# Two LSTM layers, linear attention between them, and a feed-forward block

A Trainium2 kernel in raw Bass, and a series of changes to it. Each change is traced through the code, then its result is given.

The kernel runs two LSTM layers one time step at a time, in halves of `CH` steps, and `STEPS` steps make one trip of the `Fori` loops. PE adds bias, input products and recurrent products into PSUM banks (`gbank`, `ibank`, `bankV`, `fbank`), ACT applies the gate functions, and DVE updates the cell state and forms `ring`, `h_hi` and `h_lo` for the next step. Attention products run beside the steps of the first layer and the opening steps of the second, and the feed-forward block runs beside the steps of the second, mostly in `bankU` and `bankY`, while `fill` issues dummy matmuls. Bias values of the gates in `SEEDED` for the next half are copied by ACT from `seeds` into the gate banks. Ordering between engines is by explicit semaphore counts, raised with `then_inc` or `sem_inc` and awaited with `wait_ge`.

## The inputs

The reference program's inputs, by name, type and shape:

~~~text
x: float32 [16, 128, 128]
cond_1024: float32 [16, 128]
L0_cond_Wx: float32 [128, 512]
L0_cond_Wh: float32 [128, 512]
L0_cond_b: float32 [512]
L0_attn_W_theta: float32 [32, 128]
L0_attn_W_phi: float32 [32, 128]
L0_attn_W_g: float32 [128, 128]
L0_cond2_Wx: float32 [128, 512]
L0_cond2_Wh: float32 [128, 512]
L0_cond2_b: float32 [512]
L0_ffn_W1: float32 [128, 512]
L0_ffn_b1: float32 [512]
L0_ffn_W2: float32 [512, 128]
L0_ffn_b2: float32 [128]
~~~

## The kernel

This version passes the check below. Parts that the changes do not touch are left out, as marked.

~~~python
import math
from contextlib import ExitStack
import concourse.bass as bass
from concourse import mybir
def build(nc, x, cond, l1_wx, l1_wh, l1_b, w_theta, w_phi, w_g,
          l2_wx, l2_wh, l2_b, f_w1, f_b1, f_w2, f_b2, out):
    f32 = mybir.dt.float32
    bf16 = mybir.dt.bfloat16
    f16 = mybir.dt.float16
    ALU = mybir.AluOpType
    ACT = mybir.ActivationFunctionType
    NB, T, D = x.shape
    H = D
    LAT = w_theta.shape[0]
    P = 128
    CH = P // NB
    NCH = T // CH
    ITER = NCH // 2
    STEPS = 2 * CH
    NJ = f_w1.shape[1] // P
    FILL1 = [0, 4, 1, 2, 1, 4, 2, 4]
    FILL2 = [2, 2, 1, 2, 2, 2, 3, 3]
    GI, GF, GO, GG = range(4)
    SEEDED = [GG, GI, GO]
    SC_OUT = 1.0 / math.sqrt(D)
    Z_UNIT = 2.0 ** 10
    W_LOW, W_HIGH = 2.0 ** 8, 2.0 ** 18
    i32 = mybir.dt.int32
    EXPONENT = 0x7F800000
    ctx = ExitStack()
    with ctx:
        def sb(name, shape, dt=f32):
            return ctx.enter_context(nc.sbuf_tensor(name, shape, dt))
        def ps(name):
            return ctx.enter_context(nc.psum_tensor(name, [P, 512], f32))
        def sem(name):
            return ctx.enter_context(nc.semaphore(name))
# ... lines 38 to 102 left out
        def shared_cols(p, g):
            if g == GO:
                return bankV[:, (2 + p) * P:(3 + p) * P]
            return (gbank if g == GG else ibank)[:, p * P:(p + 1) * P]
# ... lines 107 to 172 left out
        block = ctx.enter_context(nc.Block())
        def gate_cols(g):
            return slice(g * H, (g + 1) * H)
        x_ctb = x.rearrange("b (c t) d -> c t b d", t=CH)
        out_tb = out.rearrange("b (c t) d -> c t b d", t=CH)
        def h_unit(layer):
            return scale[layer][:, 0:1]
        def w_unit(layer):
            return scale[layer][:, 1:2]
        def h_back(layer):
            return scale[layer][:, 2:3]
        def pair_back(layer):
            return scale[layer][:, 3:4]
        def part(layer, which, g):
            return wh_parts[layer][:, which, gate_cols(g)]
        def rest_of_first(g):
            nc.vector.scalar_tensor_tensor(out=part(0, 1, g), in0=wh[0][:, gate_cols(g)], scalar=w_unit(0),
                                           in1=part(0, 0, g), op0=ALU.mult, op1=ALU.subtract
                                           ).then_inc(parts_ready[0], 1)
        PARTS = [2 + 3, 3 + 2]
        SCALED = 10
        SET2 = 1 + 2 + 1
        def at(eng, value):
            return value if isinstance(value, int) else eng.snap(value)
        @block.sync
        def _(sp):
            sp.dma_start(x_rows[:, 0, :], x_ctb[0]).then_inc(rows_loaded[0], 16)
            sp.dma_start(cond_rows[:], cond).then_inc(cond_loaded, 16)
            sp.wait_ge(bias1_cleared, 1)
            sp.dma_start(bias[0][0:1, :], l1_b.unsqueeze(0)).then_inc(bias1_loaded, 16)
            sp.dma_start(x_rows[:, 1, :], x_ctb[1]).then_inc(rows_loaded[1], 16)
            sp.sem_inc(rows_moved[0], 32)
            sp.sem_inc(rows_moved[1], 16)
            def move_rows(c, slot):
                sp.wait_ge(rows_kept, c + 3 + (c == NCH - 1))
                sp.dma_start(rows_t[c * CH:(c + 1) * CH, :, :], rows[:, slot, :]).then_inc(rows_moved[slot], 16)
# ... lines 209 to 228 left out
            def store(c, slot, count):
                sp.wait_ge(y_copied, count + 1)
                sp.dma_start(out_tb[c], y_sb[:, slot, :]).then_inc(y_stored[slot], 16)
# ... lines 232 to 248 left out
        def _(pool):
            nc.gpsimd.memset(ident[:], 0.0).then_inc(ident_ready, 1)
            pool.wait_ge(ident_ready, 1)
            nc.gpsimd.affine_select(out=ident[:], in_=ident[:], compare_op=ALU.not_equal, fill=1.0, base=0,
                                    pattern=[[-1, P]], channel_multiplier=1).then_inc(ident_ready, 1)
            nc.gpsimd.memset(wtp[:], 0.0).then_inc(wtp_cleared, 1)
# ... lines 255 to 257 left out
            pool.dma_start(wg_rows[:], w_g).then_inc(attn_w_loaded, 16)
            nc.gpsimd.memset(bias[1][:], 0.0).then_inc(bias2_cleared, 1)
            pool.wait_ge(bias2_cleared, 1)
            pool.dma_start(bias[1][0:1, :], l2_b.unsqueeze(0)).then_inc(weights2_loaded, 16)
            pool.dma_start(wx[1][:], l2_wx).then_inc(weights2_loaded, 16)
            pool.dma_start(wh[1][:], l2_wh).then_inc(wh2_loaded, 16)
            pool.dma_start(w1[:], f_w1).then_inc(weights2_loaded, 16)
            pool.dma_start(w2[:], f_w2.rearrange("(j p) d -> p j d", p=P)).then_inc(weights2_loaded, 16)
            pool.dma_start(b1[:], f_b1.rearrange("(j p) -> p j", p=P),
                           allow_slow_non_contiguous=True).then_inc(weights2_loaded, 16)
            pool.dma_start(b2[:], f_b2.unsqueeze(0).broadcast_to([P, D])).then_inc(weights2_loaded, 16)
            nc.gpsimd.memset(x2T[:, NCH, :], 0.0).then_inc(set2_ready, 1)
            nc.gpsimd.memset(rows[:, 0, :], 0.0).then_inc(rows_cleared, 1)
        UP_BANKS = [bankU, cell, gbank, fbank[0]]
        @block.tensor
        def _(pe):
            def gate_out(p, g):
                return fbank[p][:, 0:P] if g == GF else shared_cols(p, g)
            def step_out(p, t, g):
                return gate_out(p, g)[:, NB * t:NB * t + NB]
            def bias_gate(layer, p, g, start=False):
                return nc.tensor.matmul(gate_out(p, g), bias[layer][:, gate_cols(g)], ones[:],
                                        start=start or g == GF, stop=False, skip_group_check=True)
            def project_gate(layer, p, g, tile):
                return nc.tensor.matmul(gate_out(p, g), wx[layer][:, gate_cols(g)], tile,
                                        start=False, stop=False, skip_group_check=True)
            warm_four = warm_w[:].unsqueeze(1).broadcast_to([P, 4, P])
            warm_three = warm_w[:].unsqueeze(1).broadcast_to([P, 3, P])
            def keep_warm(n):
                for k in range(n):
                    nc.tensor.matmul(fbank[k % 2][:, :], warm_w[:], warm_four, start=True, stop=True)
            def fill(p, n):
                for _ in range(n):
                    nc.tensor.matmul(fbank[1 - p][:, P:4 * P], warm_w[:], warm_three, start=False, stop=True,
                                     skip_group_check=True)
            def initial(layer, g):
                return nc.tensor.matmul(step_out(0, 0, g), wh[layer][:, gate_cols(g)], h0[:], start=False,
                                        stop=True, skip_group_check=True)
            def top_product(layer, out, made=2):
                pe.wait_ge(scale_made[layer], made)
                nc.tensor.matmul(out, ones[:], w_diag[:], start=True, stop=True).then_inc(top_ready[layer], 1)
            def step(layer, s, count, o_parts=None, after_seeds={}):
                p, t = s // CH, s % CH
                def passes(h, g, parts):
                    if h is h_hi and 0 in parts and g in after_seeds:
                        pe.wait_ge(seeded, after_seeds[g])
                    for part in parts:
                        last = nc.tensor.matmul(step_out(p, t, g), wh_parts[layer][:, part, gate_cols(g)],
                                                h[:, (s - 1) % STEPS, :],
                                                start=False, stop=True, skip_group_check=True)
                    return last
                pe.wait_ge(h_ready[layer], count)
                nc.tensor.matmul(step_out(p, t, GF), whf[layer][:], ring[:, (s - 1) % STEPS, :],
                                 start=False, stop=True, skip_group_check=True).then_inc(f_ready[layer], 1)
                pe.wait_ge(hi_ready[layer], count)
                passes(h_hi, GG, (0, 1))
                passes(h_hi, GI, (0,))
                pe.wait_ge(lo_ready[layer], count)
                passes(h_lo, GG, (0, 1)).then_inc(g_ready[layer], 1)
                passes(h_hi, GI, (1,))
                passes(h_lo, GI, (0, 1)).then_inc(i_ready[layer], 1)
                if o_parts:
                    pe.wait_ge(parts_ready[layer], o_parts)
                passes(h_hi, GO, (0, 1))
                passes(h_lo, GO, (0, 1)).then_inc(o_ready[layer], 1)
            first_two = hist[:, 0:2, :].rearrange("p c n -> p (c n)")
            pe.wait_ge(consts_ready, 1)
            keep_warm(7)
            fill(0, 1)
            pe.wait_ge(ident_ready, 2)
            pe.wait_ge(rows_loaded[0], 16)
            nc.tensor.transpose(bankU[:, 0:P], x_rows[:, 0, :], ident[:]).then_inc(x_transposed, 1)
            fill(0, 1)
            pe.wait_ge(cond_loaded, 16)
            nc.tensor.transpose(bankY[:, 0:NB], cond_rows[:], ident[0:NB, 0:NB]).then_inc(cond_transposed, 1)
            pe.wait_ge(consts_ready, 2)
            pe.wait_ge(bias1_loaded, 16)
            bias_gate(0, 0, GG, start=True)
            pe.wait_ge(wh1_loaded, 16)
            pe.wait_ge(h0_kept, 1)
# ... lines 338 to 342 left out
            pe.wait_ge(wx1_loaded, 16)
            project_gate(0, 0, GG, xT[:, 0, :]).then_inc(g_ready[0], 1)
            project_gate(0, 0, GI, xT[:, 0, :]).then_inc(i_ready[0], 1)
            nc.tensor.matmul(bankV[:, :], zeros[:, 0:P], warm_four, start=True, stop=True, skip_group_check=True)
# ... lines 347 to 359 left out
            def row_products(half, bank):
                nc.tensor.matmul(bank[:, 0:2 * D], ring[:, CH * half:CH * half + CH, :].rearrange("p t b -> p (t b)"),
                                 proj[:].rearrange("p a n -> p (a n)"), start=True, stop=True).then_inc(rows_ready, 1)
            def score_products(c0, keys, q0, n):
                return nc.tensor.matmul(bankY[:, 2 * P + c0:2 * P + c0 + n], keys, queries[:, q0:q0 + n],
                                        start=True, stop=True)
            def early_attention(values, c0, q0, n):
                return nc.tensor.matmul(bankV[:, q0:q0 + n], values, scores[:, c0:c0 + n],
                                        start=False, stop=True, skip_group_check=True)
            def rhs(i, p):
                return xT[:, bass.ds(i * 2 + (p + 1), 1), :].rearrange("p c n -> p (c n)")
            def beside1(i, s, first=False, last=False):
                p, t = s // CH, s % CH
                if t == 0:
                    pe.wait_ge(rows_loaded[1 - p], i * 16 + 16 * (p + 1))
                    nc.tensor.transpose(bankU[:, 0:P], x_rows[:, 1 - p, :], ident[:]).then_inc(x_transposed, 1)
                if s == 2 and first:
                    pe.wait_ge(rows_kept, 1)
                    pe.sem_inc(rows_ready, 1)
                if t == 0 and not (first and s == 0):
                    pe.wait_ge(rows_kept, i * 2 + (p + 1))
                    row_products(1 - p, bankY)
                if t == 0:
                    if first and s == 0:
                        pe.wait_ge(scale_made[0], 3)
                    bias_gate(int(last), 1 - p, GF)
                if s == 1 and first:
                    pe.wait_ge(o_done[0], 2)
                    for g in SEEDED:
                        bias_gate(0, 1, g).then_inc(bias_spread, 1)
                if t == 2:
                    pe.wait_ge(xT_kept, i * 2 + (p + 2))
                    nc.tensor.matmul(bankU[:, 0:2 * P], proj_at[:], first_two, start=True, stop=True
                                     ).then_inc(queries_ready, 1)
                if t == 4:
                    pe.wait_ge(queries_kept, i * 2 + (p + 1))
                    pe.wait_ge(rows_kept, i * 2 + (p + 2))
                    score_products(0, ring[:, CH * (1 - p):CH * (2 - p), :].rearrange("p t b -> p (t b)"), 0, 2 * P
                                   ).then_inc(scores_ready, 1)
                if t == 2 and not last:
                    project_gate(0, 1 - p, GF, rhs(i, p))
                if s == 5 and first:
                    pe.wait_ge(scale_made[1], 5)
                fill(p, FILL1[t])
                if last:
                    fill(p, {2: 1, 3: 3, 4: 1}.get(t, 0))
                if t in (3, 4):
                    for g in (SEEDED[0:2], SEEDED[2:3])[t - 3]:
                        pe.wait_ge(seeded, i * 6 + (3 * p + 3))
                        pe.wait_ge(o_done[0], i * STEPS + (s + 1))
                        if last:
                            initial(1, g)
                        else:
                            project_gate(0, 1 - p, g, rhs(i, p))
                if t == 6:
                    pe.wait_ge(scores_kept, i * 2 + (p + 1))
                    pe.wait_ge(o_done[0], i * STEPS + (s + 1))
                    early_attention(rows[:, p, D:2 * D], 0, 0, 2 * P)
            def seeds_before(c, t):
                return {1: {GG: c * 3 + 1, GI: c * 3 + 2}, 2: {GO: c * 3 + 3}}.get(t, {})
            for s in range(STEPS):
                if s == 1:
                    pe.wait_ge(parts_ready[0], 4)
                if s > 0:
                    step(0, s, s, o_parts=PARTS[0] if s == 1 else None,
                         after_seeds=seeds_before(1, s - CH) if s > CH else {GG: 3} if s == 2 else {})
                if s == 8:
                    pe.wait_ge(seeds2_kept, 1)
                beside1(0, s, first=True)
                if s == 4:
                    top_product(1, bankU[:, 2 * P:3 * P], 4)
                if s == 7:
                    pe.wait_ge(weights2_loaded, 96)
                    for k, g in enumerate(SEEDED):
                        nc.tensor.matmul(bankU[:, k * P:(k + 1) * P], bias[1][:, gate_cols(g)], ones[:],
                                         start=True, stop=True).then_inc(bias_spread, 1)
            with pe.Fori(1, ITER - 1) as i:
                for s in range(STEPS):
                    step(0, s, i * STEPS + s, after_seeds=seeds_before(i * 2 + s // CH, s % CH))
                    beside1(i, s)
            for s in range(STEPS):
                if s == CH:
                    pe.wait_ge(set2_ready, SET2)
                step(0, s, (ITER - 1) * STEPS + s, after_seeds=seeds_before(NCH - 2 + s // CH, s % CH))
                beside1(ITER - 1, s, last=s >= CH)
            last_keys = ring[:, CH:STEPS, :].rearrange("p t b -> p (t b)")
            pe.wait_ge(h_ready[0], T)
            score_products(0, last_keys, 0, P).then_inc(scores_ready, 1)
            nc.tensor.matmul(bankU[:, D:2 * D], last_keys, proj[:, 1, :], start=True, stop=True
                             ).then_inc(rows_ready, 1)
            nc.tensor.matmul(fbank[1][:, 0:D], last_keys, proj[:, 0, :], start=True, stop=True).then_inc(rows_ready, 1)
            fill(1, 1)
            pe.wait_ge(scores_kept, NCH + 1)
            pe.wait_ge(rows_kept, NCH + 2)
            early_attention(rows[:, 0, D:2 * D], 0, 0, P).then_inc(early_attn_ready, 1)
            pe.wait_ge(rows_kept, NCH + 3)
            bias_gate(1, 1, GF)
            fill(1, 1)
            pe.wait_ge(x2_first, 1)
            project_gate(1, 0, GG, x2T[:, 0, :]).then_inc(g_ready[1], 1)
            project_gate(1, 0, GI, x2T[:, 0, :]).then_inc(i_ready[1], 1)
            project_gate(1, 0, GO, x2T[:, 0, :]).then_inc(o_ready[1], 1)
# ... lines 462 to 464 left out
            def outer_pair(q):
                if q >= 1:
                    pe.wait_ge(p_kept, q)
                for k in range(2):
                    last = nc.tensor.matmul(bankU[:, P * k:P * k + P],
                                            rows_t[:, 2 * q + k, 0:D], rows_t[:, 2 * q + k, D:2 * D],
                                            start=True, stop=True)
                last.then_inc(outer_ready, 1)
            LATE = T - STEPS
            def attend_pair(q):
                pe.wait_ge(p_kept, q + 1)
                if q >= 1:
                    pe.wait_ge(x2_done, q)
                for k in range(2):
                    last = nc.tensor.matmul(bankY[:, LATE * k:LATE * k + LATE],
                                            p_batch[:, 2 * q + k, :],
                                            hist_late[:, 2 * q + k, :], start=True, stop=True)
                last.then_inc(late_attn_ready, 1)
            def ffn_up(half, j, bank=bankU):
                return nc.tensor.matmul(bank[:, P * j:P * j + P],
                                        w1[:, j * P:j * P + P],
                                        ring[:, CH * half:CH * half + CH, :].rearrange("p t b -> p (t b)"),
                                        start=True, stop=True)
            def ffn_down(j):
                return nc.tensor.matmul(bankY[:, 0:D], relu[:, j, :], w2[:, j, :], start=False, stop=(j == NJ - 1))
            def residual(x2):
                return nc.tensor.matmul(bankY[:, 0:D], x2, ident[:], start=True, stop=False)
            for s in range(STEPS):
                if s == 2:
                    pe.wait_ge(x2_first, 2)
                if s > 0:
                    step(1, s, s, after_seeds={4: {GG: 3 * NCH + 1}, 5: {GI: 3 * NCH + 2}, 6: {GO: 3 * NCH + 3},
                                               12: {GG: 3 * NCH + 4, GI: 3 * NCH + 5}, 13: {GO: 3 * NCH + 6}}.get(s, {}))
                if s == 0:
                    nc.tensor.matmul(bankU[:, 0:D], hist[:, 0, :], proj[:, 1, :], start=True, stop=True
                                     ).then_inc(rows0_ready, 1)
                    score_products(0, last_keys, P, P)
                    score_products(P, hist[:, 0, :], P, P).then_inc(scores_ready, 1)
                if s == 1:
                    pe.wait_ge(rows0_kept, 1)
                    pe.wait_ge(scores_kept, NCH + 2)
                    fill(0, 2)
                    pe.wait_ge(o_done[1], 2)
                    early_attention(rows[:, 0, D:2 * D], 0, P, P)
                    early_attention(rows0[:], P, P, P).then_inc(early_attn_ready, 1)
                if s == 2:
                    pe.wait_ge(rows_moved[1], 16 * (ITER + 1))
                    pe.wait_ge(rows_moved[0], 16 * (ITER + 2))
                if 2 <= s < 2 + NB // 2:
                    outer_pair(s - 2)
                if s == 2:
                    project_gate(1, 1, GF, x2T[:, 1, :])
                if 4 <= s < 4 + NB // 2:
                    attend_pair(s - 4)
                fill(s // CH, {2: 1, 3: 2, 12: 2, 13: 1, 14: 1, 15: 1}.get(s, 0))
                if s in (4, 5, 6):
                    pe.wait_ge(seeded, 3 * NCH + s - 3)
                    pe.wait_ge(o_done[1], s + 1)
                    last = project_gate(1, 1, SEEDED[s - 4], x2T[:, 1, :])
                    if s == 6:
                        last.then_inc(x2_projected, 1)
                if s == 8:
                    bias_gate(1, 0, GF)
                if s in (10, 11):
                    if s == 10:
                        pe.wait_ge(p_kept, NB // 2)
                    for j in (2 * s - 20, 2 * s - 19):
                        last = ffn_up(0, j)
                    if s == 11:
                        last.then_inc(hidden_ready, 2)
                if s == 12:
                    pe.wait_ge(x2_done, NB // 2)
                    project_gate(1, 0, GF, x2T[:, 2, :])
                    pe.wait_ge(seeded, 3 * NCH + 4)
                    pe.wait_ge(o_done[1], 13)
                    project_gate(1, 0, GG, x2T[:, 2, :])
                if s == 13:
                    pe.wait_ge(seeded, 3 * NCH + 6)
                    pe.wait_ge(o_done[1], 14)
                    project_gate(1, 0, GI, x2T[:, 2, :])
                    project_gate(1, 0, GO, x2T[:, 2, :]).then_inc(x2_projected, 1)
                if s == 14:
                    residual(x2T[:, 0, :])
                    pe.wait_ge(relu_done, 4 + 2)
                    ffn_down(0)
                    ffn_down(1)
                if s == 15:
                    pe.wait_ge(relu_done, 4 + 4)
                    ffn_down(2)
                    ffn_down(3).then_inc(y_ready, 2)
            with pe.Fori(1, ITER) as i:
                for s in range(STEPS):
                    p, t = s // CH, s % CH
                    c = i * 2 + p
                    step(1, s, i * STEPS + s,
                         after_seeds={SEEDED[t - 1]: c * 3 + (3 * NCH + t)} if t in (1, 2, 3) else {})
                    if t == 0:
                        pe.wait_ge(y_copied, c + 1)
                        for j in range(2):
                            ffn_up(1 - p, j)
                    if t == 1:
                        for j in range(2, 4):
                            last = ffn_up(1 - p, j)
                        last.then_inc(hidden_ready, 1)
                    if t == 2:
                        pe.wait_ge(xres_loaded[1 - p], i * 16 + 16)
                        pe.wait_ge(y_copied, c + 1)
                        residual(xres[:, 1 - p, :])
                    if t == 4:
                        pe.wait_ge(relu_done, c * 4 + 2)
                        ffn_down(0)
                        ffn_down(1)
                    if t == 5:
                        pe.wait_ge(relu_done, c * 4 + 4)
                        ffn_down(2)
                        ffn_down(3).then_inc(y_ready, 1)
                    if t == 2:
                        pe.wait_ge(xin_loaded[1 - p], i * 16 + 16)
                    if t == 2:
                        bias_gate(1, 1 - p, GF)
                        project_gate(1, 1 - p, GF, xin[:, 1 - p, :])
                    fill(p, FILL2[t])
                    if t in (3, 6, 7):
                        pe.wait_ge(seeded, c * 3 + (3 * NCH + {3: 1, 6: 2, 7: 3}[t]))
                        pe.wait_ge(o_done[1], i * STEPS + (s + 1))
                        last = project_gate(1, 1 - p, {3: GG, 6: GI, 7: GO}[t], xin[:, 1 - p, :])
                        if t == 7:
                            last.then_inc(x2_projected, 1)
            pe.wait_ge(xres_loaded[1], 16 * (ITER + 1))
            pe.wait_ge(y_copied, NCH + 1)
            residual(xres[:, 1, :])
            pe.wait_ge(hi_ready[1], T)
            for j in range(NJ):
                ffn_up(1, j, UP_BANKS[j]).then_inc(hidden_ready, 1)
            for j in range(NJ):
                if j % 2 == 0:
                    pe.wait_ge(relu_done, 4 * NCH + 1 + j // 2)
                else:
                    pe.wait_ge(relu_act_done, 1 + j // 2)
                last = ffn_down(j)
            last.then_inc(y_ready, 1)
        @block.scalar
        def _(act):
            act.dma_start(wh[0][:], l1_wh).then_inc(wh1_loaded, 16)
            act.dma_start(wx[0][:], l1_wx).then_inc(wx1_loaded, 16)
            act.wait_ge(ident_ready, 2)
            nc.scalar.activation(warm[:], ident[:, 0:1], ACT.Sigmoid)
            act.wait_ge(x_transposed, 1)
            nc.scalar.mul(xT[:, 0, :], bankU[:, 0:P], Z_UNIT).then_inc(xT_kept, 1)
            act.wait_ge(cond_transposed, 1)
            nc.scalar.mul(h0[:], bankY[:, 0:NB], Z_UNIT).then_inc(h0_kept, 1)
            def high_parts(layer):
                nc.scalar.mul(wh_parts[layer][:, 0, :], wh[layer][:], w_unit(layer)).then_inc(parts_ready[layer], 1)
            def keep_proj(k):
                if k == 0:
# ... lines 620 to 622 left out
                    nc.scalar.mul(proj[:, 1, :], bankY[:, P:2 * P], h_back(0))
                else:
                    nc.scalar.mul(proj_at[:], bankY[:, 2 * P:3 * P], pair_back(0)).then_inc(rows_kept, 1)
            def set_layer2(s):
                if s == 4:
                    act.wait_ge(weights2_loaded, 96)
                    nc.scalar.mul(wx[1][:, 0:2 * H], wx[1][:, 0:2 * H], Z_UNIT).then_inc(set2_ready, 1)
                if s == 5:
# ... lines 631 to 636 left out
                if s == 14:
                    nc.scalar.mul(whf[1][:], wh[1][:, gate_cols(GF)], w_unit(1)).then_inc(parts_ready[1], 1)
                if s == 15:
                    nc.scalar.mul(w1[:], w1[:], h_back(1)).then_inc(set2_ready, 1)
            def step(layer, s, n, first=False, opening=False):
                p, t = s // CH, s % CH
                n1 = n + 1
                if opening:
                    act.sem_inc(f_done[layer], 1)
                else:
                    act.wait_ge(f_ready[layer], n1)
                    nc.scalar.activation(fgate[:], fbank[p][:, NB * t:NB * t + NB],
                                         ACT.Sigmoid, scale=1.0 / Z_UNIT).then_inc(f_done[layer], 1)
                if first:
                    act.wait_ge(scale_made[0], SCALED - 2)
                    high_parts(0)
                act.wait_ge(g_ready[layer], n1)
                nc.scalar.activation(g_slots, shared_cols(p, GG)[:, NB * t:NB * t + NB],
                                     ACT.Tanh, scale=1.0 / Z_UNIT).then_inc(scan_inputs[layer], 1)
                act.wait_ge(i_ready[layer], n1)
                nc.scalar.activation(i_slots, shared_cols(p, GI)[:, NB * t:NB * t + NB],
                                     ACT.Sigmoid, scale=1.0 / Z_UNIT).then_inc(scan_inputs[layer], 1)
                act.wait_ge(o_ready[layer], n1)
                nc.scalar.activation(ogate[:], shared_cols(p, GO)[:, NB * t:NB * t + NB],
                                     ACT.Sigmoid, scale=1.0 / Z_UNIT).then_inc(o_done[layer], 1)
                act.wait_ge(c_ready[layer], n1)
                nc.scalar.activation(tanhc, c_psum, ACT.Tanh).then_inc(h_inputs[layer], 1)
            def keep_rows(slot, i, c, bank=bankY):
                act.wait_ge(rows_moved[slot], i * 16 + 16)
                act.wait_ge(rows_ready, c + 1)
                nc.scalar.copy(rows[:, slot, :], bank[:, 0:2 * D]).then_inc(rows_kept, 1)
            def keep_seeds(k):
                act.wait_ge(bias_spread, k + 1)
                nc.scalar.copy(seeds[0][:, k, :], shared_cols(1, SEEDED[k])).then_inc(seeded, 1)
            def seed(layer, p, kinds):
                for k in kinds:
                    nc.scalar.copy(shared_cols(1 - p, SEEDED[k]), seeds[layer][:, k, :]).then_inc(seeded, 1)
            def beside1(i, s, first=False, last=False):
                p, t = s // CH, s % CH
                if first and s == 1:
                    for k in range(3):
                        keep_seeds(k)
                if first and s == 7:
                    act.wait_ge(bias_spread, 6)
                    nc.scalar.copy(seeds[1][:].rearrange("p k n -> p (k n)"), bankU[:, 0:3 * P]
                                   ).then_inc(seeds2_kept, 1)
                if t < 2 and not (first and s < 2):
                    seed(int(last), p, ((0, 1), (2,))[t])
                if t == 1:
                    c = at(act, i * 2 + (p + 1))
                    act.wait_ge(x_transposed, i * 2 + (p + 2))
                    nc.scalar.mul(xT[:, bass.ds(c, 1), :].rearrange("p c n -> p (c n)"),
                                  bankU[:, 0:P], Z_UNIT).then_inc(xT_kept, 1)
                if t == 2 and s == 2 and first:
                    act.wait_ge(rows_cleared, 1)
                    nc.scalar.copy(same_batch[:].rearrange("p (c n) -> p c n", c=2),
                                   bankY[:, 3 * P:4 * P].unsqueeze(1).broadcast_to([P, 2, P])).then_inc(rows_kept, 1)
                elif t == 2:
                    keep_rows(p, i, i * 2 + p)
                if t == 3:
                    act.wait_ge(queries_ready, i * 2 + (p + 1))
                    nc.scalar.copy(queries[:], bankU[:, 0:2 * P]).then_inc(queries_kept, 1)
            for s in range(STEPS):
                step(0, s, s, first=s == 0, opening=s == 0)
# ... lines 701 to 703 left out
                set_layer2(s)
            with act.Fori(1, ITER - 1) as i:
                for s in range(STEPS):
                    step(0, s, i * STEPS + s)
                    beside1(i, s)
            for s in range(STEPS):
                step(0, s, (ITER - 1) * STEPS + s)
                beside1(ITER - 1, s, last=s >= CH)
            act.wait_ge(rows_moved[0], ITER * 16 + 16)
            act.wait_ge(rows_ready, NCH + 1)
            nc.scalar.copy(rows[:, 0, D:2 * D], bankU[:, D:2 * D]).then_inc(rows_kept, 1)
            act.wait_ge(rows_ready, NCH + 2)
            nc.scalar.copy(rows[:, 0, 0:D], fbank[1][:, 0:D]).then_inc(rows_kept, 1)
            for s in range(STEPS):
                step(1, s, s, opening=s == 0)
                if s == 0:
                    act.wait_ge(rows0_ready, 1)
                    nc.scalar.copy(rows0[:], bankU[:, 0:D]).then_inc(rows0_kept, 1)
                seed(1, s // CH, {3: (0,), 4: (1,), 5: (2,), 11: (0, 1), 12: (2,)}.get(s, ()))
                if 2 <= s < 2 + NB // 2:
                    q = s - 2
                    act.wait_ge(outer_ready, q + 1)
                    nc.scalar.copy(p_batch[:, 2 * q:2 * q + 2, :].rearrange("p a n -> p (a n)"),
                                   bankU[:, 0:2 * D]).then_inc(p_kept, 1)
            with act.Fori(1, ITER) as i:
                for s in range(STEPS):
                    step(1, s, i * STEPS + s)
                    if s % CH < 3:
                        seed(1, s // CH, (s % CH,))
            for j in (1, 3):
                act.wait_ge(hidden_ready, NCH + 1 + j)
                nc.scalar.activation(relu[:, j, :], UP_BANKS[j][:, P * j:P * j + P], ACT.Relu,
                                     bias=b1[:, j:j + 1]).then_inc(relu_act_done, 1)
        @block.vector
        def _(dve):
            nc.vector.memset(warm_w[:], 1.0).then_inc(consts_ready, 1)
            nc.vector.memset(bias[0][:], 0.0).then_inc(bias1_cleared, 1)
            nc.vector.memset(ones[:], Z_UNIT)
            nc.vector.memset(zeros[:], 0.0).then_inc(consts_ready, 1)
            nc.vector.memset(ring[:, CH:STEPS, :], 0.0).then_inc(ring_cleared, 1)
# ... lines 744 to 751 left out
            def most_of(out, cols, layer, loaded):
                dve.wait_ge(loaded, 16)
                nc.vector.tensor_reduce(out, wh[layer][:, cols], axis=mybir.AxisListType.X, op=ALU.max,
                                        apply_absolute_value=True).then_inc(scale_made[layer], 1)
            def spread_most(layer, made):
                dve.wait_ge(scale_made[layer], made)
                nc.vector.tensor_scalar(w_diag[:], ident[:], w_most[layer][:], 1.0 / Z_UNIT, ALU.mult,
                                        ALU.mult).then_inc(scale_made[layer], 1)
            def top_of(layer, top):
                dve.wait_ge(top_ready[layer], 1)
                nc.vector.tensor_reduce(w_top[:], top, axis=mybir.AxisListType.X, op=ALU.max
                                        ).then_inc(scale_made[layer], 1)
# ... lines 764 to 770 left out
            def inverse_of(layer, made):
                dve.wait_ge(scale_made[layer], made)
                nc.vector.tensor_tensor(out=w_inv[:].bitcast(i32), in0=w_pow[:].bitcast(i32), in1=exponent[:],
                                        op=ALU.bitwise_xor).then_inc(scale_made[layer], 1)
# ... lines 775 to 797 left out
            rest_of_first(GG)
            def step(layer, s, n, first=False, opening=False):
                n1 = n + 1
                if not opening:
                    dve.wait_ge(f_done[layer], n1)
                    nc.vector.tensor_tensor(out=fc_slots, in0=fgate[:], in1=c_psum,
                                            op=ALU.mult).then_inc(scan_inputs[layer], 1)
                dve.wait_ge(scan_inputs[layer], n * 3 + 3)
                nc.vector.tensor_tensor_scan(out=c_scan, data0=scan_mul, data1=scan_add, initial=0.0,
                                             op0=ALU.mult, op1=ALU.add).then_inc(c_ready[layer], 1)
                if first:
                    rest_of_first(GI)
                dve.wait_ge(o_done[layer], n1)
                nc.vector.tensor_tensor(out=ogate_h[:], in0=ogate[:], in1=unit_fill[layer][:],
                                        op=ALU.mult).then_inc(h_inputs[layer], 1)
                dve.wait_ge(h_inputs[layer], n * 2 + 2)
                nc.vector.tensor_tensor(out=ring[:, s, :], in0=tanhc, in1=ogate_h[:],
                                        op=ALU.mult).then_inc(h_ready[layer], 1)
                nc.vector.tensor_tensor(out=h_hi[:, s, :], in0=tanhc, in1=ogate_h[:],
                                        op=ALU.mult).then_inc(hi_ready[layer], 1)
                dve.wait_ge(hi_ready[layer], n1)
                nc.vector.tensor_tensor(out=h_lo[:, s, :], in0=ring[:, s, :], in1=h_hi[:, s, :],
                                        op=ALU.subtract).then_inc(lo_ready[layer], 1)
                if first:
                    rest_of_first(GO)
            def keep_scores(n):
                nc.vector.tensor_tensor(out=scores[:, 0:n], in0=bankY[:, 2 * P:2 * P + n], in1=same_batch[:, 0:n],
                                        op=ALU.mult).then_inc(scores_kept, 1)
            def early_x2(c):
                dve.wait_ge(early_attn_ready, c + 1)
                nc.vector.scalar_tensor_tensor(out=x2T[:, c, :], in0=xT[:, c, :], scalar=1.0 / Z_UNIT,
                                               in1=bankV[:, P * c:P * c + P], op0=ALU.mult, op1=ALU.add
                                               ).then_inc(x2_first, 1)
            def beside1(i, s):
                p, t = s // CH, s % CH
                if t == 5:
                    dve.wait_ge(scores_ready, i * 2 + (p + 1))
                    keep_scores(2 * P)
                if t == CH - 1:
                    kept = ring[:, CH * p:CH * p + CH, :]
                    if isinstance(i, int):
                        out = hist[:, p, :].rearrange("p (t b) -> p t b", b=NB)
                    else:
                        out = hist_late[:, :, bass.ds(i * STEPS + (p * CH - STEPS), CH)].rearrange("p b t -> p t b")
                    nc.vector.tensor_copy(out, kept).then_inc(hist_done, 1)
# ... lines 843 to 846 left out
            for s in range(STEPS):
# ... lines 848 to 858 left out
                if s == 4:
                    top_of(1, bankU[:, 2 * P:3 * P])
                if s == 6:
                    power_of(1, 5)
# ... lines 863 to 882 left out
            def late_x2(q):
                dve.wait_ge(late_attn_ready, q + 1)
                nc.vector.scalar_tensor_tensor(out=late(x2T)[:, 2 * q:2 * q + 2],
                                               in0=late(xT)[:, 2 * q:2 * q + 2], scalar=1.0 / Z_UNIT,
                                               in1=bankY[:, 0:2 * (T - STEPS)].rearrange(
                                                   "p (b c t) -> p b c t", b=2, t=CH),
                                               op0=ALU.mult, op1=ALU.add).then_inc(x2_done, 1)
            def late(tile):
                return tile[:, 2:NCH, :].rearrange("p c (t b) -> p b c t", b=NB)
            dve.sem_inc(y_copied, 2)
            dve.sem_inc(relu_done, 4)
            def relu_block(j, bank=bankU):
                nc.vector.tensor_scalar(relu[:, j, :], bank[:, P * j:P * j + P],
                                        b1[:, j:j + 1], 0.0, ALU.add, ALU.max).then_inc(relu_done, 1)
            for s in range(STEPS):
                step(1, s, s, opening=s == 0)
                if s == 0:
                    dve.wait_ge(scores_ready, NCH + 2)
                    keep_scores(2 * P)
                if s == 1:
                    early_x2(1)
                if 4 <= s < 4 + NB // 2:
                    late_x2(s - 4)
                if s == 12:
                    dve.wait_ge(hidden_ready, 2)
                    relu_block(0)
                    relu_block(1)
                if s == 13:
                    relu_block(2)
                    relu_block(3)
                if s == 15:
                    dve.wait_ge(y_stored[0], 16)
                    dve.wait_ge(y_ready, 2)
                    nc.vector.tensor_tensor(out=y_sb[:, 0, :], in0=bankY[:, 0:D], in1=b2[:],
                                            op=ALU.add).then_inc(y_copied, 1)
            with dve.Fori(1, ITER) as i:
                for s in range(STEPS):
                    p, t = s // CH, s % CH
                    step(1, s, i * STEPS + s)
                    c = i * 2 + p
                    if t == 2:
                        dve.wait_ge(hidden_ready, c + 1)
                        relu_block(0)
                        relu_block(1)
                    if t == 3:
                        relu_block(2)
# ... lines 929 to 934 left out
            for j in (0, 2):
                dve.wait_ge(hidden_ready, NCH + 1 + j)
                relu_block(j, UP_BANKS[j])
            dve.wait_ge(y_stored[1], 16 * ITER + 16)
            dve.wait_ge(y_ready, NCH + 1)
            nc.vector.tensor_tensor(out=y_sb[:, 1, :], in0=bankY[:, 0:D], in1=b2[:], op=ALU.add).then_inc(y_copied, 1)
_INS = ['x', 'cond_1024', 'L0_cond_Wx', 'L0_cond_Wh', 'L0_cond_b', 'L0_attn_W_theta', 'L0_attn_W_phi', 'L0_attn_W_g',
        'L0_cond2_Wx', 'L0_cond2_Wh', 'L0_cond2_b', 'L0_ffn_W1', 'L0_ffn_b1', 'L0_ffn_W2', 'L0_ffn_b2']
def kernel(**inputs):
# ... lines 944 to 946 left out
    from concourse.bass_utils import run_bass_kernel_spmd as _run
    nc = _bacc.Bacc("TRN2", target_bir_lowering=False, num_devices=1)
    arrays, args = {}, []
    for name in _INS:
        a = _np.ascontiguousarray(inputs[name])
        arrays[f"in_{name}_dram"] = a
        args.append(nc.dram_tensor(f"in_{name}_dram", a.shape, _mybir.dt.from_np(a.dtype), kind="ExternalInput").ap())
    x = inputs['x']
    out = nc.dram_tensor("out_0_dram", tuple(x.shape), _mybir.dt.float32, kind="ExternalOutput").ap()
# ... lines 956 to 959 left out
~~~

## The check

Each version is built for the chip and then run in the instruction-level simulator with its race detector on. The run must end, and the outputs must be finite and agree with the reference within bounds. A version can fail by a data race (a PSUM bank conflict among them), a semaphore race, a deadlock, NaN or inf, wrong values, a read of memory that it has not written, or a refusal by the build. The simulator fills memory that was never written with NaN and refuses most reads of bytes that still belong to an earlier tile.

## Change 1, to the kernel above

~~~diff
--- before.py
+++ after.py
@@ -422,23 +422,19 @@
                     pe.wait_ge(parts_ready[0], 4)
                 if s > 0:
                     step(0, s, s, o_parts=PARTS[0] if s == 1 else None,
-                         after_seeds=seeds_before(1, s - CH) if s > CH else {GG: 3} if s == 2 else {})
+                         after_seeds=seeds_before(1, s - CH) if s > CH else
+                         {SEEDED[s - 3]: s - 2} if 3 <= s <= 5 else {})
                 if s == 8:
                     pe.wait_ge(seeds2_kept, 1)
                 beside1(0, s, first=True)
                 if s == 4:
                     top_product(1, bankU[:, 2 * P:3 * P], 4)
-                if s == 7:
-                    pe.wait_ge(weights2_loaded, 96)
-                    for k, g in enumerate(SEEDED):
-                        nc.tensor.matmul(bankU[:, k * P:(k + 1) * P], bias[1][:, gate_cols(g)], ones[:],
-                                         start=True, stop=True).then_inc(bias_spread, 1)
             with pe.Fori(1, ITER - 1) as i:
                 for s in range(STEPS):
                     step(0, s, i * STEPS + s, after_seeds=seeds_before(i * 2 + s // CH, s % CH))
                     beside1(i, s)
             for s in range(STEPS):
-                if s == CH:
+                if s == CH - 1:
                     pe.wait_ge(set2_ready, SET2)
                 step(0, s, (ITER - 1) * STEPS + s, after_seeds=seeds_before(NCH - 2 + s // CH, s % CH))
                 beside1(ITER - 1, s, last=s >= CH)
~~~

The change drops the three `bias[1]` matmuls at `s == 7`, replaces the `seeded` wait of step 2 by waits in steps 3 to 5, and moves the `set2_ready` wait one step earlier. Two things are to be checked: whether the matmuls of step 2 stay ordered against the `keep_seeds` copies from the same banks, and whether `bias_spread` reaches the 6 awaited before `seeds[1]` is copied.

At `s == 1` PE passes `pe.wait_ge(o_done[0], 2)` and raises `bias_spread` after each of three `bias_gate` matmuls. ACT's `keep_seeds(0)` waits for the first and reads `shared_cols(1, GG)`, which is `gbank[:, 128:256]`. That copy therefore follows the step 1 output-gate `Sigmoid`, and `step` issues the `Tanh` into `tanhc` directly after it, so the copy also follows the `Tanh`.

In step 2 PE writes `step_out(0, 2, GG)`, `gbank[:, 32:48]`. `after_seeds` is now empty at `s == 2`; its first entry, `GG` at 1, arrives at `s == 3`. The waits before the write are `h_ready[0]` and `hi_ready[0]` at 2, which DVE raises from the step 1 `Tanh`. Neither depends on the copy, so PE can write `gbank` while ACT reads it: a data race, although the columns differ.

`bias_spread` got three increments at `s == 1` and three from the dropped matmuls. `act.wait_ge(bias_spread, 6)` now finds 3, and PE would stall on `seeds2_kept` at `s == 8`. That deadlock begins with ACT's wait at `s == 7`, five steps later, so the race in step 2 is met first.

Verdict: it fails with a data race.

Result: the version failed with a data race.

~~~text
PsumBankConflict: PSUM bank conflict (core 0): PE WRITE(gbank) and the earlier Activation READ(gbank) both use PSUM bank 2, partitions 0-31, and nothing orders them: the earlier instruction is Activation instruction #18 and engine PE is only synchronized with Activation instructions through #17. Two engines may not access one 2048-byte PSUM bank within the same 32-partition quadrant at the same time, reads included and whether or not their bytes overlap (here partitions 0-127 on Activation and 0-127 on PE): the bank is one single-ported RAM per partition and the hardware does not arbitrate. On trn2 the NEFF runs to completion and NRT reports TRAINIUM_NC_ERROR_TYPE_PSUM_COLLISION (NRT_EXEC_COMPLETED_WITH_ERR, code 1004), a colliding read can return corrupted data and a colliding Activation or DVE write is mostly dropped; measured for every pairing of a PE write, an Activation read or write and a DVE read or write in one block, clean across quadrants and across banks. Order the two with a semaphore wait, or put them on different banks. (neuron-cc's scheduler fences such pairs, in a pass concourse does not run; Tile serializes the accesses to each PSUM bank.)
[cut]
~~~

## Change 2, to the kernel above

~~~diff
--- before.py
+++ after.py
@@ -284,11 +284,11 @@
             warm_four = warm_w[:].unsqueeze(1).broadcast_to([P, 4, P])
             warm_three = warm_w[:].unsqueeze(1).broadcast_to([P, 3, P])
             def keep_warm(n):
-                for k in range(n):
-                    nc.tensor.matmul(fbank[k % 2][:, :], warm_w[:], warm_four, start=True, stop=True)
+                for _ in range(n):
+                    nc.tensor.matmul(bankV[:, :], warm_w[:], warm_four, start=True, stop=True)
             def fill(p, n):
                 for _ in range(n):
-                    nc.tensor.matmul(fbank[1 - p][:, P:4 * P], warm_w[:], warm_three, start=False, stop=True,
+                    nc.tensor.matmul(fbank[1 - p][:, P:4 * P], warm_w[:], warm_three, start=True, stop=True,
                                      skip_group_check=True)
             def initial(layer, g):
                 return nc.tensor.matmul(step_out(0, 0, g), wh[layer][:, gate_cols(g)], h0[:], start=False,
~~~

The change points the `keep_warm` matmuls at `bankV` instead of the two `fbank` banks and issues the `fill` matmuls with `start=True`. Two things are to be checked: whether the partial sums in `fbank[1 - p][:, 0:P]` keep their written bits across each `fill`, and whether what `keep_warm` leaves in `bankV` is replaced before any matmul accumulates there.

At `s == 0`, `bias_gate(int(last), 1 - p, GF)` opens `fbank[1][:, 0:P]`, and at `t == 2` `project_gate(0, 1 - p, GF, rhs(i, p))` is to add the input product with `start=False`. Between them `t == 1` issues `fill(p, FILL1[t])`, four matmuls into columns 128 to 511 of the same bank, now with `start=True`. The Trainium skill, "PSUM — Partial Sum Buffer", states that such a matmul clears the written bits of the whole 2 KiB bank in the quadrants it writes, and that a later matmul without it overwrites where the bit is clear.

So the projection replaces the bias. The fills at `t` 2 to 7 clear the bits again, and from `s == 8` each `whf` matmul replaces the projection. The forget gate of steps 8 to 15 sees the recurrent product alone.

`keep_warm(7)` leaves its products in all 512 columns of `bankV`. The later `nc.tensor.matmul(bankV[:, :], zeros[:, 0:P], warm_four, start=True` rewrites all 512 with zero before `early_attention` accumulates there. That place holds; the outputs are wrong through the forget gate.

Verdict: it gives wrong values.

Result: the version gave wrong values.

~~~text
output 0 (16, 128, 128): relative error 8.497e-02 (under 2e-2 is asked for); farthest at (11, 35, 123): -0.9053944945335388 for -0.24745847284793854
~~~

## Change 3, to the kernel above

~~~diff
--- before.py
+++ after.py
@@ -518,7 +518,7 @@
                     attend_pair(s - 4)
                 fill(s // CH, {2: 1, 3: 2, 12: 2, 13: 1, 14: 1, 15: 1}.get(s, 0))
                 if s in (4, 5, 6):
-                    pe.wait_ge(seeded, 3 * NCH + s - 3)
+                    pe.wait_ge(seeded, NCH + 1)
                     pe.wait_ge(o_done[1], s + 1)
                     last = project_gate(1, 1, SEEDED[s - 4], x2T[:, 1, :])
                     if s == 6:
@@ -535,11 +535,10 @@
                 if s == 12:
                     pe.wait_ge(x2_done, NB // 2)
                     project_gate(1, 0, GF, x2T[:, 2, :])
-                    pe.wait_ge(seeded, 3 * NCH + 4)
+                    pe.wait_ge(seeded, NCH + 2)
                     pe.wait_ge(o_done[1], 13)
                     project_gate(1, 0, GG, x2T[:, 2, :])
                 if s == 13:
-                    pe.wait_ge(seeded, 3 * NCH + 6)
                     pe.wait_ge(o_done[1], 14)
                     project_gate(1, 0, GI, x2T[:, 2, :])
                     project_gate(1, 0, GO, x2T[:, 2, :]).then_inc(x2_projected, 1)
~~~

The change lowers the `seeded` counts awaited before the layer 2 `project_gate` calls at `s` 4, 5, 6 and 12, and removes that wait at `s == 13`. Two things are to be checked: whether each `seed` copy into `shared_cols(1, g)` is complete before `project_gate` adds to it at `s` 4 to 6, and whether the same holds for `shared_cols(0, g)` at `s` 12 and 13.

Layer 1 leaves `seeded` at `3 * NCH`: three from `keep_seeds` and three `seed` copies in each of the other `NCH - 1` halves. The lowered counts `NCH + 1` and `NCH + 2` are met on arrival and order nothing. However, `step(1, s, s, after_seeds=...)` stands earlier in the same trip. In steps 4, 5 and 6 `passes(h_hi, ...)` waits for `3 * NCH + 1`, `+ 2` and `+ 3` before `GG`, `GI` and `GO`. ACT's copies into `shared_cols(1, g)` at `s` 3, 4 and 5 raise exactly these counts. Each `project_gate` follows the wait for its own copy on the one PE stream, and `pe.wait_ge(o_done[1], s + 1)` still covers the gate reads of that step.

At `s` 11 ACT copies `GG` and `GI` into `shared_cols(0, g)`, at 12 `GO`, raising `3 * NCH + 4` to `+ 6`. Step 12 waits for `+ 4` before `GG` and `+ 5` before `GI`; step 13 waits for `+ 6` before `GO`. `project_gate` for `GG` comes after step 12, for `GI` and `GO` after step 13, with `o_done[1]` at 13 and 14 kept. Every copy is complete before PE adds to it.

Verdict: it passes the check.

Result: the version passed the check.
